# A change to a kernel

A Trainium2 kernel in Tile for eight cores. Each change is traced through the code before it is run; then its result is given, and at the end why.

## The inputs

From the reference program:

~~~python
kernel_name = 'mk_recurrent_d1_jaxref_r4_8e75fa'
~~~

The reference program's inputs, by name, type and shape, before any split over the cores:

~~~text
L0_attn_x: bfloat16 [8, 1024, 256]
L0_attn_Wq: bfloat16 [256, 256]
L0_attn_Wk: bfloat16 [256, 256]
L0_attn_Wv: bfloat16 [256, 256]
L0_attn_Wo: bfloat16 [256, 256]
L0_attn_rel_emb: bfloat16 [32, 16]
L0_ffn_router_weight: bfloat16 [8, 256]
L0_ffn_gate_up_proj: bfloat16 [8, 512, 256]
L0_ffn_down_proj: bfloat16 [8, 256, 256]
~~~

## The kernel

This version passes the check below.

~~~python
from contextlib import ExitStack
import numpy as np
import ml_dtypes
from math import log
import concourse.bass as bass
from concourse import mybir
F32 = mybir.dt.float32
BF = mybir.dt.bfloat16
I32 = mybir.dt.int32
U32 = mybir.dt.uint32
ACT = mybir.ActivationFunctionType
ALU = mybir.AluOpType
AX = mybir.AxisListType
BFN = ml_dtypes.bfloat16
S, D, H, HD, E, F = 1024, 256, 16, 16, 8, 256
NT = S // 128
NSL = 23
RW = 258
MESH = ("core_a", "core_b", "hbm")
GROUP = [list(range(8))]
def input_shard_spec():
    return {
        "L0_attn_x": (MESH, None, None),
        "L0_ffn_gate_up_proj": (MESH, None, None),
        "L0_ffn_down_proj": (MESH, None, None),
    }
def _rope_table():
    inv = 1.0 / 10000.0 ** (np.arange(0, HD, 2, dtype=np.float32) / HD)
    fr = np.outer(np.arange(S, dtype=np.float32), inv)
    emb = np.concatenate([fr, fr], -1)
    blk = np.concatenate([np.cos(emb).T, np.sin(emb).T], 0)
    return np.tile(blk, (4, 1)).astype(np.float32)
def _buckets():
    rp = np.arange(256)
    large = 16 + (np.log(np.maximum(rp.astype(np.float32), 1.0) / np.float32(16)) / np.float32(log(8)) * np.float32(16)).astype(np.int32)
    return np.where(rp < 16, rp, np.minimum(large, 31))
def _bias_onehot():
    b = _buckets()
    o = np.zeros((33, 384), np.float32)
    for j in range(383):
        d = j - 127
        if d < 0:
            o[32, j] = 1.0
        else:
            o[b[d], j] += 1.0
            o[31, j] -= 1.0
    return o
def _dupsum():
    r = np.arange(128)
    return ((r[:, None] // 32 == r[None] // 32) & (r[:, None] % 16 == r[None] % 16)).astype(np.float32)
def _bf_consts():
    i = np.eye(128, dtype=np.float32)
    u = np.triu(np.ones((128, 128), np.float32), 1)
    return np.concatenate([i, i[::-1], _dupsum(), u, np.ones((128, 128), np.float32)], 1).astype(BFN)
def _row_ids():
    t = np.arange(NT)[None, :, None] * 128 + np.arange(128)[:, None, None]
    return (t + 1024 * np.arange(2)[None, None, :]).astype(np.int32)
def _small_consts():
    e = np.arange(8, dtype=np.float32)
    t = np.arange(24, dtype=np.float32)
    return np.tile(np.concatenate([e, t])[None], (128, 1)).astype(np.float32)
def kernel(tc, ins, outs):
    nc = tc.nc
    x = ins["L0_attn_x"]
    out = outs[0]
    c_bf = nc.inline_tensor(_bf_consts(), name="c_bf")
    c_rope = nc.inline_tensor(_rope_table(), name="c_rope")
    c_oh = nc.inline_tensor(_bias_onehot().astype(BFN), name="c_bias_onehot")
    c_rid = nc.inline_tensor(_row_ids().reshape(128, 16), name="c_rid")
    c_sm = nc.inline_tensor(_small_consts(), name="c_small")
    eb_dram = nc.dram_tensor("eb_scratch", [16, 384], BF)
    xg_d = nc.dram_tensor("xg_scratch", [NSL * 128, RW], BF)
    y_d = nc.dram_tensor("y_scratch", [2 * S, D], BF)
    PE, AC, DV, PO, SP = (mybir.EngineType.PE, mybir.EngineType.Activation, mybir.EngineType.DVE, mybir.EngineType.Pool, mybir.EngineType.SP)
    with (
        tc.sbuf_pool(name="const", bufs=1) as cp,
        tc.sbuf_pool(name="keep", bufs=1) as kp,
        tc.sbuf_pool(name="tmp", bufs=2) as tp,
        tc.psum_pool(name="psS", bufs=2) as pS,
        tc.psum_pool(name="psA", bufs=1) as pA,
        tc.psum_pool(name="psM", bufs=3) as pM,
    ):
        def misc(dt=F32):
            t = pM.tile([128, 512], F32, tag="m")
            return t if dt == F32 else t[:].bitcast(BF)
        xb = kp.tile([128, NT, D], BF, name="xb")
        xr = x[0].rearrange("(t p) d -> p t d", p=128)
        cbf = cp.tile([128, 640], BF, name="cbf")
        ident, flip, dup, utri, ones = (cbf[:, i * 128:(i + 1) * 128] for i in range(5))
        wraw = {}
        for nm in ("Wq", "Wk", "Wv", "Wo"):
            wraw[nm] = cp.tile([128, 2, D], BF, name="w_" + nm)
        def loadw(eng, nm):
            eng.dma_start(out=wraw[nm][:], in_=ins["L0_attn_" + nm][:, :].rearrange("(b p) n -> p b n", p=128))
        gu = cp.tile([128, 4, D], BF, name="gu")
        dn = cp.tile([128, 2, F], BF, name="dn")
        rw = cp.tile([E, D], BF, name="rw")
        rope = [cp.tile([128, 512], F32, name="rope%d" % n) for n in range(2)]
        oh = cp.tile([33, 384], BF, name="oh")
        rel = cp.tile([33, H], BF, name="rel")
        sm = cp.tile([128, 32], F32, name="sm")
        rid = cp.tile([128, 16], I32, name="rid")
        fill = cp.tile([128, RW], BF, name="fill")
        xn = kp.tile([128, NT, 2, RW], BF, name="xn")
        KZ = [[kp.tile([128, 4, 512], BF, name="KZ%d%d" % (g, n)) for n in range(2)] for g in range(4)]
        xnT = [kp.tile([128, 2, 512], BF, name="xnT%d" % n) for n in range(2)]
        xnR = [kp.tile([128, 2, 512], BF, name="xnR%d" % n) for n in range(2)]
        QT = [[kp.tile([128, 512], BF, name="QT%d%d" % (g, n)) for n in range(2)] for g in range(4)]
        VA = [kp.tile([128, H, 17], BF, name="VA%d" % t) for t in range(NT)]
        EB = [kp.tile([128, 4, 256], BF, name="EB%d" % g) for g in range(4)]
        wall = kp.tile([128, 8, 1536], BF, name="wall", tag="big")
        wmine = kp.tile([128, 1536], BF, name="wmine")
        G = [kp.tile([128, D], F32, name="G%d" % t) for t in range(NT)]
        ctx = [kp.tile([128, 2, D], BF, name="ctx%d" % i) for i in range(4)]
        ymine = kp.tile([128, NT, D], BF, name="ymine")
        yy = kp.tile([128, 2, NT, D], BF, name="yy")
        mh = kp.tile([128, NT], F32, name="mh")
        nc.vector.memset(rel[:], -30000.0)
        nc.gpsimd.memset(mh[:], -0.5)
        nc.gpsimd.memset(fill[:], 2.0)
        nc.sync.dma_start(out=xb[:, 0:4, :], in_=xr[:, 0:4, :])
        nc.scalar.dma_start(out=cbf[:], in_=c_bf[:, :])
        loadw(nc.sync, "Wq")
        loadw(nc.scalar, "Wk")
        nc.sync.dma_start(out=rel[0:32, :], in_=ins["L0_attn_rel_emb"][:, :])
        nc.scalar.dma_start(out=oh[:], in_=c_oh[:, :])
        nc.scalar.dma_start(out=xb[:, 4:8, :], in_=xr[:, 4:8, :])
        nc.sync.dma_start(out=rope[0][:], in_=c_rope[:, 0:512])
        loadw(nc.scalar, "Wv")
        nc.sync.dma_start(out=rw[:], in_=ins["L0_ffn_router_weight"][:, :])
        nc.sync.dma_start(out=gu[:], in_=ins["L0_ffn_gate_up_proj"][0].rearrange("(b p) d -> p b d", p=128))
        nc.sync.dma_start(out=dn[:], in_=ins["L0_ffn_down_proj"][0].rearrange("(b p) d -> p b d", p=128))
        nc.sync.dma_start(out=sm[:], in_=c_sm[:, :])
        nc.sync.dma_start(out=rid[:], in_=c_rid[:, :])
        nc.sync.dma_start(out=xg_d[:, :].rearrange("(s p) d -> p s d", p=128), in_=fill[:].unsqueeze(1).to_broadcast([128, NSL, RW]))
        nc.vector.memset(KZ[0][0][:], 0.0)
        nc.vector.memset(KZ[1][0][:], 0.0)
        nc.gpsimd.memset(KZ[2][0][:].bitcast(F32), 0.0)
        nc.gpsimd.memset(KZ[3][0][:].bitcast(F32), 0.0)
        pb = misc()
        nc.tensor.matmul(pb[0:16, 0:384], lhsT=rel[:], rhs=oh[:], start=True, stop=True)
        eb0 = tp.tile([16, 384], BF, name="eb0", bufs=1)
        nc.scalar.activation(eb0[:], pb[0:16, 0:384], ACT.Exp)
        nc.scalar.dma_start(out=eb_dram[:, :], in_=eb0[:])
        def padded(nm):
            wp = cp.tile([128, 2, H, 4, 8], BF, name="p_" + nm)
            wv = wraw[nm][:].rearrange("p b (h u e) -> p b h u e", h=H, u=2)
            for b in range(2):
                nc.gpsimd.tensor_copy(wp[:, b, :, 0:2, :], wv[:, b])
                nc.gpsimd.tensor_scalar(wp[:, b, :, 2, :], wv[:, b, :, 1, :], -1.0, 0.0, ALU.mult, ALU.add)
                nc.gpsimd.tensor_copy(wp[:, b, :, 3, :], wv[:, b, :, 0, :])
            return wp[:].rearrange("p b h u e -> p b (h u e)")
        lnt = {}
        def ln_stats(hf):
            st = tp.tile([128, 4, 6], F32, name="st%d" % hf, bufs=1)
            mv = tp.tile([128, 4, 2], F32, name="mv%d" % hf, bufs=1)
            ve = tp.tile([128, 4], F32, name="ve%d" % hf, bufs=1)
            rstd = tp.tile([128, 4], F32, name="rstd%d" % hf, bufs=1)
            for i in range(4):
                nc.vector.bn_stats(st[:, i, :], xb[:, 4 * hf + i, :])
            for i in range(4):
                nc.vector.bn_aggr(mv[:, i, :], st[:, i, :])
            nc.vector.tensor_scalar(ve[:], mv[:, :, 1], 1e-5, None, ALU.add)
            nc.gpsimd.tensor_tensor(rstd[:], ve[:], mh[:, 0:4], ALU.pow)
            lnt[hf] = (mv, rstd)
        def ln_apply(hf):
            mv, rstd = lnt[hf]
            for i in range(4):
                t = 4 * hf + i
                nc.vector.tensor_scalar(xn[:, t, 0, 0:256], xb[:, t, :], mv[:, i, 0:1], rstd[:, i:i + 1], ALU.subtract, ALU.mult)
            for db in range(2):
                px = misc(BF)
                for i in range(4):
                    nc.tensor.transpose(px[:, i * 128:(i + 1) * 128], xn[:, 4 * hf + i, 0, db * 128:(db + 1) * 128], ident)
                nc.vector.tensor_copy(xnT[hf][:, db, :], px[:, 0:512])
            for db in range(2):
                nc.gpsimd.tensor_copy(xnR[hf][:, db, :].rearrange("p (t q) -> p t q", t=4), rev(xnT[hf][:, db, :]))
        def rev(ap):
            return bass.AP(ap.tensor, ap.offset + 127, [list(ap.ap[0]), [128, 4], [-1, 128]])
        def qk(g, n):
            pk = misc()
            for b in range(2):
                nc.tensor.matmul(pk[:], lhsT=wkp[:, b, g * 128:(g + 1) * 128], rhs=rev(xnT[n][:, b, :]), start=b == 0, stop=b == 1)
            ka = tp.tile([128, 512], BF, name="ka")
            nc.vector.tensor_tensor(ka[:].rearrange("p (t q) -> p t q", t=4), pk[:].rearrange("p (t q) -> p t q", t=4), rev(rope[n][:]), ALU.mult)
            pq = misc()
            for b in range(2):
                nc.tensor.matmul(pq[:], lhsT=wqp[:, b, g * 128:(g + 1) * 128], rhs=xnT[n][:, b, :], start=b == 0, stop=b == 1)
            nc.vector.scalar_tensor_tensor(QT[g][n][:], pq[:], 0.25, rope[n][:], ALU.mult, ALU.mult)
            yield
            pd = misc()
            nc.tensor.matmul(pd[:], lhsT=dup, rhs=ka[:], start=True, stop=True)
            if (g, n) == (0, 0):
                for j in range(4):
                    (nc.scalar.copy if j < 2 else nc.vector.tensor_copy)(KZ[g][n][32 * j:32 * j + 32, j, :], pd[32 * j:32 * j + 32, :])
            else:
                kd = tp.tile([128, 512], BF, name="kd")
                (nc.scalar.copy if n == 0 else nc.vector.tensor_copy)(kd[:], pd[:])
                for j in range(4):
                    nc.sync.dma_start(out=KZ[g][n][32 * j:32 * j + 32, j, :], in_=kd[32 * j:32 * j + 32, :])
            yield
        def vproj(t):
            pv = misc()
            for b in range(2):
                nc.tensor.matmul(pv[:, 0:256], lhsT=xnR[t // 4][:, b, (t % 4) * 128:(t % 4) * 128 + 128], rhs=wraw["Wv"][:, b, :], start=b == 0, stop=b == 1)
            (nc.scalar.copy if t < 4 else nc.vector.tensor_copy)(VA[t][:, :, 0:16], pv[:, 0:256].rearrange("p (h e) -> p h e", h=H))
        S_, A_ = {}, {}
        units = [(qb, g, kt) for g in range(4) for qb in (0, 1) for kt in range(2 * qb + 2)]
        units += [(qb, g, kt) for qb in (2, 3) for g in range(4) for kt in range(2 * qb + 2)]
        def geo(u):
            qb, g, kt = u
            q0 = max(kt * 128, qb * 256)
            return q0, qb * 256 + 256 - q0, q0 - kt * 128
        def scores(i):
            qb, g, kt = units[i]
            q0, w, c0 = geo(units[i])
            s = pS.tile([128, 4, 256], F32, tag="s")
            qo = q0 % 512
            for j in range(4):
                nc.tensor.matmul(s[:, j, 0:w], lhsT=KZ[g][kt // 4][:, j, (kt % 4) * 128:(kt % 4) * 128 + 128], rhs=QT[g][qb // 2][:, qo:qo + w], start=True, stop=True)
            S_[i] = s
        def expo(i):
            qb, g, kt = units[i]
            q0, w, c0 = geo(units[i])
            P = tp.tile([128, 4, 256], BF, tag="P", bufs=5)
            s = S_[i]
            nc.scalar.activation(P[:, :, 0:w], s[:, :, 0:w], ACT.Exp)
            S_[i] = P
        def nearby(i):
            qb, g, kt = units[i]
            q0, w, c0 = geo(units[i])
            P = S_[i]
            if c0 < 256:
                nw = min(256 - c0, w)
                nc.vector.tensor_tensor(P[:, :, 0:nw], P[:, :, 0:nw], EB[g][:, :, c0:c0 + nw], ALU.mult)
        def values(i):
            qb, g, kt = units[i]
            q0, w, c0 = geo(units[i])
            P = S_.pop(i)
            if kt == 0:
                A_[qb, g] = pA.tile([128, 2, 4, 17], F32, tag="acc", name="acc")
            acc = A_[qb, g]
            first = kt == 0
            for qt in range(2):
                qa = qb * 256 + qt * 128
                if qa < q0:
                    continue
                for j in range(4):
                    pvm = nc.tensor.matmul(acc[:, qt, j, :], lhsT=P[:, j, qa - q0: qa - q0 + 128], rhs=VA[kt][:, 4 * g + j, :], start=first, stop=(kt == qb * 2 + qt), skip_group_check=True)
                    first = False
            return pvm
        def norm(i):
            qb, g, kt = units[i]
            if kt != 2 * qb + 1:
                return
            av = tp.tile([128, 2, 4, 17], F32, tag="av")
            nc.vector.tensor_copy(av[:], A_.pop((qb, g))[:])
            rec = tp.tile([128, 2, 4], F32, tag="rec")
            nc.vector.reciprocal(rec[:], av[:, :, :, 16])
            (nc.gpsimd if qb == 2 else nc.vector).tensor_tensor(ctx[qb][:, :, 64 * g:64 * g + 64].rearrange("p t (j e) -> p t j e", j=4), av[:, :, :, 0:16], rec[:].unsqueeze(3).to_broadcast([128, 2, 4, 16]), ALU.mult)
        def final(t):
            qb, qt = t // 2, t % 2
            pcb = misc(BF)
            for b in range(2):
                nc.tensor.transpose(pcb[:, b * 128:(b + 1) * 128], ctx[qb][:, qt, b * 128:(b + 1) * 128], ident)
            yield
            cT = tp.tile([128, 2, 128], BF, tag="cT")
            nc.vector.tensor_copy(cT[:], pcb[:, 0:256].rearrange("p (b q) -> p b q", b=2))
            yield
            ps = misc()
            for b in range(2):
                nc.tensor.matmul(ps[:, 0:256], lhsT=cT[:, b, :], rhs=wraw["Wo"][:, b, :], start=b == 0, stop=b == 1)
            yield
            sg = tp.tile([128, 256], F32, tag="sgf")
            nc.vector.scalar_tensor_tensor(sg[:], ps[:, 0:256], 0.5, G[t][:], ALU.mult, ALU.mult)
            (nc.vector if qb == 3 else nc.gpsimd).tensor_tensor(ymine[:, t, :], sg[:], xb[:, t, :], ALU.add)
            yield
        def wtrans():
            for db in range(2):
                pt = misc(BF)
                for fb in range(4):
                    nc.tensor.transpose(pt[:, fb * 128:(fb + 1) * 128], gu[:, fb, db * 128:(db + 1) * 128], ident)
                nc.scalar.copy(wmine[:, db * 512:(db + 1) * 512], pt[:, 0:512])
            pt = misc(BF)
            for fb in range(2):
                for hb in range(2):
                    nc.tensor.transpose(pt[:, fb * 256 + hb * 128: fb * 256 + hb * 128 + 128], dn[:, hb, fb * 128:(fb + 1) * 128], ident)
            nc.scalar.copy(wmine[:, 1024:1536], pt[:, 0:512])
        r1 = lambda shape, dt, nm: tp.tile(shape, dt, name=nm, bufs=1)
        sidx = r1([128, 16], U32, "sidx")
        eti = r1([128, 24], I32, "eti")
        w1 = kp.tile([128, NT], F32, name="w1")
        w2 = kp.tile([128, NT], F32, name="w2")
        sm_one = kp.tile([128, E], F32, name="sm_one")
        nc.gpsimd.memset(sm_one[:], 1.0)
        def router():
            prt = misc(BF)
            rwT = tp.tile([128, 2, E], BF, name="rwT", bufs=1)
            for b in range(2):
                nc.tensor.transpose(prt[:, b * 8:b * 8 + 8], rw[:, b * 128:(b + 1) * 128], ident[0:8, 0:8])
            nc.vector.tensor_copy(rwT[:], prt[:, 0:16].rearrange("p (b e) -> p b e", b=2))
            plg = misc()
            for t in range(NT):
                for b in range(2):
                    nc.tensor.matmul(plg[:, t * 8:t * 8 + 8], lhsT=xnT[t // 4][:, b, (t % 4) * 128:(t % 4) * 128 + 128], rhs=rwT[:, b, :], start=b == 0, stop=b == 1)
            lg = r1([128, NT, E], F32, "lg")
            nc.vector.tensor_copy(lg[:], plg[:, 0:64].rearrange("p (t e) -> p t e", t=NT))
            srt = r1([128, NT, 8], F32, "srt")
            ix = r1([128, NT, 8], U32, "ix")
            for t in range(NT):
                nc.vector.max(srt[:, t, :], lg[:, t, :])
                nc.vector.max_index(ix[:, t, :], srt[:, t, :], lg[:, t, :])
            yield
            ixf = r1([128, NT, 2], F32, "ixf")
            nc.vector.tensor_copy(ixf[:], ix[:, :, 0:2])
            pick = r1([128, NT, 2, E], BF, "pick")
            nc.vector.tensor_tensor(pick[:].rearrange("p t k e -> p (t k) e"), ixf[:].rearrange("p t k -> p (t k)").unsqueeze(2).to_broadcast([128, 16, 8]),
                                    sm[:, 0:8].unsqueeze(1).to_broadcast([128, 16, 8]), ALU.is_equal)
            both = r1([128, NT, E], BF, "both")
            nc.vector.tensor_tensor(both[:], pick[:, :, 0, :], pick[:, :, 1, :], ALU.add)
            yield
            prk = misc()
            rk = prk[:, 0:72].rearrange("p (t e) -> p t e", e=8)
            nc.tensor.matmul(rk[:, 0:8, :], lhsT=utri, rhs=both[:], start=True, stop=False, skip_group_check=True)
            for t in range(NT):
                nc.tensor.matmul(rk[:, t + 1:9, :], lhsT=ones, rhs=both[:, t, :].unsqueeze(1).to_broadcast([128, 8 - t, E]), start=False, stop=t == NT - 1, skip_group_check=True)
            yield
            ni = r1([128, E], I32, "ni")
            nc.vector.tensor_scalar(ni[:], rk[:, 8, :], 127.0, None, ALU.add)
            ns = r1([128, E], I32, "ns")
            nc.vector.tensor_scalar(ns[:], ni[:], 7, None, ALU.logical_shift_right)
            nf = r1([128, E], F32, "nf")
            nc.vector.tensor_copy(nf[:], ns[:])
            end = r1([128, E], F32, "end")
            nc.vector.tensor_tensor_scan(end[:], sm_one[:], nf[:], 0.0, ALU.mult, ALU.add)
            beg = r1([128, E], F32, "beg")
            nc.vector.tensor_tensor(beg[:], end[:], nf[:], ALU.subtract)
            nc.vector.tensor_scalar(beg[:], beg[:], 128.0, None, ALU.mult)
            slot = r1([128, NT, E], F32, "slot")
            nc.vector.tensor_tensor(slot[:], rk[:, 0:8, :], beg[:].unsqueeze(1).to_broadcast([128, NT, E]), ALU.add)
            sel = r1([128, NT, 2, E], F32, "sel")
            nc.vector.tensor_tensor(sel[:], pick[:], slot[:].unsqueeze(2).to_broadcast([128, NT, 2, E]), ALU.mult)
            sid = r1([128, NT, 2], F32, "sid")
            nc.vector.tensor_reduce(sid[:], sel[:], AX.X, ALU.add)
            nc.vector.tensor_copy(sidx[:], sid[:].rearrange("p t k -> p (t k)"))
            yield
            cmpt = r1([128, 24, E], F32, "cmpt")
            nc.vector.tensor_tensor(cmpt[:], end[:].unsqueeze(1).to_broadcast([128, 24, E]), sm[:, 8:32].unsqueeze(2).to_broadcast([128, 24, E]), ALU.is_le)
            etf = r1([128, 24], F32, "etf")
            nc.vector.tensor_reduce(etf[:], cmpt[:], AX.X, ALU.add)
            nc.vector.tensor_scalar(eti[:], etf[:], 7.0, None, ALU.min)
            dd = r1([128, NT], F32, "dd")
            nc.vector.tensor_tensor(dd[:], srt[:, :, 1], srt[:, :, 0], ALU.subtract)
            ee = r1([128, NT], F32, "ee")
            nc.scalar.activation(ee[:], dd[:], ACT.Exp)
            wden = r1([128, NT], F32, "wden")
            nc.vector.tensor_scalar(wden[:], ee[:], 2.0, 2.0, ALU.mult, ALU.add)
            nc.vector.reciprocal(w1[:], wden[:])
            nc.vector.tensor_tensor(w2[:], w1[:], ee[:], ALU.mult)
        def scatter():
            scat = []
            for t in range(NT):
                for k in range(2):
                    i = nc.gpsimd.indirect_dma_start(
                        out=xg_d[:, :], out_offset=bass.IndirectOffsetOnAxis(ap=sidx[:, 2 * t + k:2 * t + k + 1], axis=0),
                        in_=xn[:, t, k, :], in_offset=None)
                    for p in scat:
                        tc.declare_no_dep(i.ins, p.ins, reason="slots are distinct")
                    scat.append(i)
            return scat[-1]
        xgs_, wst_, xgT_, pg_, hT_, py_ = {}, {}, {}, {}, {}, {}
        def moe_load(ti):
            if ti >= NSL:
                return
            if ti % 2 == 0:
                nn = min(2, NSL - ti)
                xgs = tp.tile([128, 2, RW], BF, tag="xgs", bufs=4)
                nc.sync.dma_start(out=xgs[:, 0:nn, :], in_=xg_d[128 * ti:128 * ti + 128 * nn, :].rearrange("(s p) d -> p s d", p=128))
                xgs_[ti // 2] = xgs
            wst = tp.tile([128, 1536], BF, tag="wst", bufs=4)
            er = nc.sync.value_load(eti[0:1, ti:ti + 1], min_val=0, max_val=7)
            nc.sync.dma_start(out=wst[:], in_=wall[:, bass.ds(er, 1), :].rearrange("p o f -> p (o f)"))
            wst_[ti] = wst
        def moe_xt(ti):
            if ti >= NSL:
                return
            nn = min(2, NSL - ti)
            pt = misc(BF)
            for i in range(nn):
                for db in range(2):
                    nc.tensor.transpose(pt[:, (2 * i + db) * 128:(2 * i + db) * 128 + 128], xgs_[ti // 2][:, i, db * 128:(db + 1) * 128], ident)
            xgT = tp.tile([128, 4, 128], BF, tag="xgT", bufs=2)
            nc.vector.tensor_copy(xgT[:, 0:2 * nn, :], pt[:, 0:256 * nn].rearrange("p (i q) -> p i q", q=128))
            xgT_[ti // 2] = xgT
        def moe_gu(ti):
            pg = misc()
            wst, xgT = wst_[ti], xgT_[ti // 2]
            for fb in range(4):
                for b in range(2):
                    nc.tensor.matmul(pg[:, fb * 128:(fb + 1) * 128], lhsT=wst[:, b * 512 + fb * 128: b * 512 + fb * 128 + 128], rhs=xgT[:, 2 * (ti % 2) + b, :], start=b == 0, stop=b == 1)
            th = tp.tile([128, 256], BF, tag="th", bufs=2)
            nc.scalar.activation(th[:], pg[:, 0:256], ACT.Tanh, scale=0.5)
            pg_[ti] = (pg, th)
        def moe_act(ti):
            pg, th = pg_.pop(ti)
            ga = tp.tile([128, 256], F32, tag="ga", bufs=2)
            nc.vector.scalar_tensor_tensor(ga[:], th[:], 1.0, pg[:, 0:256], ALU.add, ALU.mult)
            hT = tp.tile([128, 2, 128], BF, tag="hT", bufs=2)
            nc.vector.tensor_tensor(hT[:].rearrange("p b q -> p (b q)"), ga[:], pg[:, 256:512], ALU.mult)
            hT_[ti] = hT
        yscat = []
        def moe_down(ti):
            if ti % 2 == 0:
                py_[ti // 2] = misc()
            py = py_[ti // 2]
            hT, wst = hT_.pop(ti), wst_.pop(ti)
            o = 256 * (ti % 2)
            for fb in range(2):
                nc.tensor.matmul(py[:, o:o + 256], lhsT=hT[:, fb, :], rhs=wst[:, 1024 + fb * 256:1024 + fb * 256 + 256], start=fb == 0, stop=fb == 1)
        def moe_out(pr):
            nn = min(2, NSL - 2 * pr)
            ysb = tp.tile([128, 2, D], BF, tag="ysb", bufs=3)
            nc.vector.tensor_copy(ysb[:, 0:nn, :], py_.pop(pr)[:, 0:256 * nn].rearrange("p (i d) -> p i d", i=nn))
            for i in range(nn):
                w = nc.gpsimd.indirect_dma_start(
                    out=y_d[:, :], out_offset=bass.IndirectOffsetOnAxis(ap=xgs_[pr][:, i, 256:258].bitcast(U32), axis=0),
                    in_=ysb[:, i, :], in_offset=None, bounds_check=2 * S - 1, oob_is_err=False)
                for p in yscat:
                    tc.declare_no_dep(w.ins, p.ins, reason="rows are distinct")
                yscat.append(w)
        def readback():
            for t in range(0, NT, 2):
                for k in range(2):
                    nc.sync.dma_start(out=yy[:, k, t:t + 2], in_=y_d[k * S + t * 128:k * S + t * 128 + 256, :].rearrange("(t p) d -> p t d", p=128))
        z_ = {}
        def mix0(t):
            z1 = tp.tile([128, D], F32, tag="z1", bufs=3)
            nc.gpsimd.tensor_scalar(z1[:], yy[:, 0, t, :], w1[:, t:t + 1], 0.0, ALU.mult, ALU.add)
            z_[t] = z1
        def mix1(t):
            z = tp.tile([128, D], F32, tag="z", bufs=3)
            nc.vector.scalar_tensor_tensor(z[:], yy[:, 1, t, :], w2[:, t:t + 1], z_[t][:], ALU.mult, ALU.add)
            z_[t] = z
        def mixt(t):
            tz = tp.tile([128, D], F32, tag="tz", bufs=3)
            nc.scalar.activation(tz[:], z_[t][:], ACT.Tanh, scale=0.5)
            z_[t] = (z_[t], tz)
        def mix2(t):
            z, tz = z_.pop(t)
            nc.vector.scalar_tensor_tensor(G[t][:], tz[:], 1.0, z[:], ALU.add, ALU.mult)
        wqp = padded("Wq")
        ln_stats(0)
        wkp = padded("Wk")
        for g in range(4):
            nc.sync.dma_start(out=EB[g][:], in_=bass.AP(eb_dram, 384 * 4 * g, [[1, 128], [384, 4], [1, 256]]))
        nc.sync.dma_start(out=rope[1][:], in_=c_rope[:, 512:1024])
        loadw(nc.sync, "Wo")
        for t in range(NT):
            nc.gpsimd.memset(VA[t][:, :, 16:17], 1.0)
        def run(gen):
            for _ in gen:
                pass
        ln_apply(0)
        run(qk(0, 0))
        vproj(0)
        vproj(1)
        ln_stats(1)
        ln_apply(1)
        wtrans()
        with tc.collective(replica_groups=GROUP, shared_outs=[wall[:]], sems=1) as cc:
            (recv,) = cc.sems
            cc.remote_dma_broadcast_einops(wall[:], wmine[:], remote_sem=recv, repeat="R p f -> S p R f")
            for t in range(NT):
                nc.gpsimd.tensor_copy(xn[:, t, 1, 0:256], xn[:, t, 0, 0:256])
                nc.gpsimd.tensor_copy(xn[:, t, :, 256:258].bitcast(I32), rid[:, 2 * t:2 * t + 2].unsqueeze(2))
            run(router())
            last = scatter()
            with tc.issue_after(last.ins):
                cc.wait_inc(recv, 16, acquire=[wall[:]])
        for g in range(4):
            nc.gpsimd.memset(KZ[g][1][:].bitcast(F32), 0.0)
        N = len(units)
        HALF = 24
        gate = None
        for i in range(HALF):
            if i % 6 == 0 and i:
                run(qk(i // 6, 0))
            if i == 2:
                vproj(2)
                vproj(3)
            scores(i)
            expo(i)
            nearby(i)
            gate = values(i)
            norm(i)
        for g in range(4):
            vproj(4 + g)
            run(qk(g, 1))
        yall = kp.tile([128, 4, 8, 2 * D], BF, name="yall", tag="big")
        outv = out[:, :, :].rearrange("r (t p) d -> t p r d", p=128)
        ships = ExitStack()
        cc_ = []
        def ship(qb):
            if not cc_:
                cc_.append(ships.enter_context(tc.collective(replica_groups=GROUP, shared_outs=[yall[:]], sems=4)))
            cc_[0].remote_dma_broadcast_einops(yall[:, qb], ymine[:, 2 * qb:2 * qb + 2, :].rearrange("p t d -> p (t d)"), remote_sem=cc_[0].sems[qb], repeat="R p f -> S p R f")
        def land(qb):
            cc_[0].wait_inc(cc_[0].sems[qb], 16, acquire=[yall[:, qb]])
            for t in range(2):
                nc.sync.dma_start(out=outv[2 * qb + t], in_=yall[:, qb, :, t * D:(t + 1) * D])
        NP = (NSL + 1) // 2
        dv = {}
        def at(step, eng, f, *a):
            dv.setdefault((step, eng), []).append((f, a))
        def moe_down2(p):
            if 2 * p + 1 < NSL:
                moe_down(2 * p + 1)
        B0 = 0
        for p in range(NP):
            b = B0 + 2 * p
            at(b - 1, "pe", moe_xt, 2 * p)
            at(b - 3, "sp", moe_load, 2 * p)
            at(b - 2, "sp", moe_load, 2 * p + 1)
            at(b, "pe", moe_gu, 2 * p)
            at(b + 1, "dv", moe_act, 2 * p)
            at(b + 1, "pe2", moe_down, 2 * p)
            if 2 * p + 1 < NSL:
                at(b + 1, "pe", moe_gu, 2 * p + 1)
                at(b + 2, "dv", moe_act, 2 * p + 1)
                at(b + 2, "pe2", moe_down, 2 * p + 1)
            at(b + 3, "dv0", moe_out, p)
        b = B0 + 2 * NP + 2
        at(b, "sp", readback)
        m0 = b + 6
        for t in range(NT):
            at(m0 + t, "dv", mix0, t)
            at(m0 + t + 1, "dv", mix1, t)
            at(m0 + t + 1, "pe", mixt, t)
            at(m0 + t + 3, "dv", mix2, t)
        f0 = m0 + 3
        fin = {t: final(t) for t in range(NT)}
        for t in range(6):
            for k, e in enumerate(("pe", "dv", "pe", "dv")):
                at(f0 + t + (k + 1) // 2, e, next, fin[t])
            if t % 2:
                at(f0 + t + 4, "po", ship, t // 2)
                at(f0 + t + 9, "po", land, t // 2)
        def do(step, eng):
            for f, a in dv.get((step, eng), ()):
                f(*a)
        with tc.manual_schedule(engines={PE, AC, DV, PO, SP}):
            for st_ in range(-3, 0):
                for e in ("sp", "dv", "pe"):
                    do(st_, e)
            scores(HALF)
            M = N - HALF
            for k in range(M + 2):
                i = HALF + k
                do(k, "sp")
                if k + 1 < M:
                    scores(i + 1)
                do(k, "dv0")
                do(k, "dv")
                if k < M:
                    expo(i)
                do(k, "pe")
                if k >= 2:
                    values(i - 2)
                do(k, "pe2")
                if 1 <= k <= M:
                    nearby(i - 1)
                if k >= 2:
                    norm(i - 2)
                do(k, "po")
            last = max(q for q, _ in dv)
            for q in range(M + 2, last + 1):
                for e in ("sp", "dv", "pe", "po"):
                    do(q, e)
            for _ in range(4):
                for t in (6, 7):
                    next(fin[t])
            ship(3)
            land(3)
            ships.close()
~~~

## The check

Each version is built for the chip and then run in the instruction-level simulator with its race detector on. The run must end, and the outputs must be finite and agree with the reference within bounds. A version can fail by a data race, a semaphore race, a deadlock, NaN or inf, wrong values, a read of memory that it has not written, or a refusal by the build. The simulator fills memory that was never written with NaN and refuses most reads of bytes that still belong to an earlier tile. Tile gives a tile its slot at its first write; tiles of one tag take their slots in the order in which the code first writes them, while other ready work may be reordered; a deadlock over slots is found when the kernel is built. The race detector takes semaphore waits and drains, with what follows from them, as order. Queue order serves between TensorE's matmuls and transposes, except in the row-tile case below; on another engine it does not order a compute instruction's write after an earlier compute instruction's read, whatever the distance. It also counts as data races, when nothing orders them, two engines on one PSUM bank and 32-partition quadrant, reads included; two matmuls from different row tiles of one tiling mode into one bank and quadrant; and two Pool instructions in which different Q7 cores both read or both write the same 16 partitions, the cores being counted from each operand's start partition. A wait on an engine's compute instruction covers its earlier compute instructions. Most reads of SBUF or PSUM bytes last written under another tensor's name are refused, padding included.

## Change 1, to the kernel above

~~~diff
--- before.py
+++ after.py
@@ -222,7 +222,7 @@
         def expo(i):
             qb, g, kt = units[i]
             q0, w, c0 = geo(units[i])
-            P = tp.tile([128, 4, 256], BF, tag="P", bufs=5)
+            P = tp.tile([128, 4, 256], BF, tag="P", bufs=4)
             s = S_[i]
             nc.scalar.activation(P[:, :, 0:w], s[:, :, 0:w], ACT.Exp)
             S_[i] = P
@@ -369,14 +369,14 @@
                     scat.append(i)
             return scat[-1]
         xgs_, wst_, xgT_, pg_, hT_, py_ = {}, {}, {}, {}, {}, {}
+        def moe_rows(p):
+            nn = min(2, NSL - 2 * p)
+            xgs = tp.tile([128, 2, RW], BF, tag="xgs", bufs=4)
+            nc.sync.dma_start(out=xgs[:, 0:nn, :], in_=xg_d[256 * p:256 * p + 128 * nn, :].rearrange("(s p) d -> p s d", p=128))
+            xgs_[p] = xgs
         def moe_load(ti):
             if ti >= NSL:
                 return
-            if ti % 2 == 0:
-                nn = min(2, NSL - ti)
-                xgs = tp.tile([128, 2, RW], BF, tag="xgs", bufs=4)
-                nc.sync.dma_start(out=xgs[:, 0:nn, :], in_=xg_d[128 * ti:128 * ti + 128 * nn, :].rearrange("(s p) d -> p s d", p=128))
-                xgs_[ti // 2] = xgs
             wst = tp.tile([128, 1536], BF, tag="wst", bufs=4)
             er = nc.sync.value_load(eti[0:1, ti:ti + 1], min_val=0, max_val=7)
             nc.sync.dma_start(out=wst[:], in_=wall[:, bass.ds(er, 1), :].rearrange("p o f -> p (o f)"))
@@ -405,7 +405,7 @@
             pg, th = pg_.pop(ti)
             ga = tp.tile([128, 256], F32, tag="ga", bufs=2)
             nc.vector.scalar_tensor_tensor(ga[:], th[:], 1.0, pg[:, 0:256], ALU.add, ALU.mult)
-            hT = tp.tile([128, 2, 128], BF, tag="hT", bufs=2)
+            hT = tp.tile([128, 2, 128], BF, tag="hT", bufs=3)
             nc.vector.tensor_tensor(hT[:].rearrange("p b q -> p (b q)"), ga[:], pg[:, 256:512], ALU.mult)
             hT_[ti] = hT
         yscat = []
@@ -434,15 +434,15 @@
                     nc.sync.dma_start(out=yy[:, k, t:t + 2], in_=y_d[k * S + t * 128:k * S + t * 128 + 256, :].rearrange("(t p) d -> p t d", p=128))
         z_ = {}
         def mix0(t):
-            z1 = tp.tile([128, D], F32, tag="z1", bufs=3)
+            z1 = tp.tile([128, D], F32, tag="z1", bufs=4)
             nc.gpsimd.tensor_scalar(z1[:], yy[:, 0, t, :], w1[:, t:t + 1], 0.0, ALU.mult, ALU.add)
             z_[t] = z1
         def mix1(t):
-            z = tp.tile([128, D], F32, tag="z", bufs=3)
+            z = tp.tile([128, D], F32, tag="z", bufs=4)
             nc.vector.scalar_tensor_tensor(z[:], yy[:, 1, t, :], w2[:, t:t + 1], z_[t][:], ALU.mult, ALU.add)
             z_[t] = z
         def mixt(t):
-            tz = tp.tile([128, D], F32, tag="tz", bufs=3)
+            tz = tp.tile([128, D], F32, tag="tz", bufs=4)
             nc.scalar.activation(tz[:], z_[t][:], ACT.Tanh, scale=0.5)
             z_[t] = (z_[t], tz)
         def mix2(t):
@@ -493,6 +493,8 @@
             nearby(i)
             gate = values(i)
             norm(i)
+        for ti in range(4):
+            moe_load(ti)
         for g in range(4):
             vproj(4 + g)
             run(qk(g, 1))
@@ -519,32 +521,35 @@
         for p in range(NP):
             b = B0 + 2 * p
             at(b - 1, "pe", moe_xt, 2 * p)
-            at(b - 3, "sp", moe_load, 2 * p)
-            at(b - 2, "sp", moe_load, 2 * p + 1)
+            at(b - 3, "sp", moe_rows, p)
+            if p >= 2:
+                at(b - 2, "sp", moe_load, 2 * p)
+                at(b - 1, "sp", moe_load, 2 * p + 1)
             at(b, "pe", moe_gu, 2 * p)
             at(b + 1, "dv", moe_act, 2 * p)
-            at(b + 1, "pe2", moe_down, 2 * p)
+            at(b + 2, "pe2", moe_down, 2 * p)
             if 2 * p + 1 < NSL:
                 at(b + 1, "pe", moe_gu, 2 * p + 1)
                 at(b + 2, "dv", moe_act, 2 * p + 1)
-                at(b + 2, "pe2", moe_down, 2 * p + 1)
-            at(b + 3, "dv0", moe_out, p)
-        b = B0 + 2 * NP + 2
+                at(b + 3, "pe2", moe_down, 2 * p + 1)
+            at(b + 4, "dv0", moe_out, p)
+        b = B0 + 2 * NP + 3
         at(b, "sp", readback)
         m0 = b + 6
+        fin = {t: final(t) for t in range(NT)}
         for t in range(NT):
-            at(m0 + t, "dv", mix0, t)
-            at(m0 + t + 1, "dv", mix1, t)
-            at(m0 + t + 1, "pe", mixt, t)
-            at(m0 + t + 3, "dv", mix2, t)
-        f0 = m0 + 3
-        fin = {t: final(t) for t in range(NT)}
-        for t in range(6):
-            for k, e in enumerate(("pe", "dv", "pe", "dv")):
-                at(f0 + t + (k + 1) // 2, e, next, fin[t])
-            if t % 2:
-                at(f0 + t + 4, "po", ship, t // 2)
-                at(f0 + t + 9, "po", land, t // 2)
+            u = m0 + t // 2
+            at(u - 1, "dv", mix0, t)
+            at(u, "dv", mix1, t)
+            at(u, "pe", mixt, t)
+            at(u + 1, "dv", mix2, t)
+            if t < 6:
+                u += 1
+                for k, e in enumerate(("pe", "dv", "pe", "dv")):
+                    at(u + (k + 1) // 2, e, next, fin[t])
+                if t % 2:
+                    at(u + 3, "po", ship, t // 2)
+                    at(u + 9, "po", land, t // 2)
         def do(step, eng):
             for f, a in dv.get((step, eng), ()):
                 f(*a)
~~~

### Trace

1. The diff, in order.
 - `expo`: tag "P" goes from 5 to 4 buffers.
 - `moe_rows(p)` is split from `moe_load` (tag "xgs", 4 buffers); `moe_load` keeps only "wst" and the `eti` read.
 - "hT" goes from 2 to 3; "z1", "z" and "tz" from 3 to 4.
 - `moe_load(0..3)` moves ahead of the `qk(g, 1)` loop, outside `manual_schedule`.
 - `moe_rows` runs at b-3, loads with p>=2 at b-2 and b-1, `moe_down` at b+2 and b+3, `moe_out` at b+4, readback at 2·NP+3.
 - The mix and final steps run two token tiles per step; ship and land are re-timed.

2. SBUF space, with slots padded to 32 bytes.
 - Const pool: 18688.
 - Keep pool: KZ 32768, "big" at its maximum 32768 (`yall`), xn 8256, G, QT, EB and yy 8192 each, and the rest, giving 134592.
 - Tmp pool before: P 10240, wst 12288, xgs 4×1056, z1/z/tz 9216, router and others, giving 58016. The old total is 211296.
 - The change is -2048 (P) + 512 (hT) + 3072 (z1, z, tz) = +1536, so 212832.
 - The Trainium skill on SBUF gives about 208 KiB usable, 212992 bytes. It fits, with next to nothing to spare; cutting P is what makes it fit.

3. Are four P slots enough? At step k, `expo(i)` writes P(i) while `values(i - 2)` comes later in the step. P(i-1) and P(i-2) are live; P(i-4) was read by `values` at step k-2. Three are live, so four suffice.

4. Early loads: who writes `eti` and `wall`? `eti` comes from `run(router())`. `wall` is acquired by `cc.wait_inc(recv, 16, acquire=[wall[:]])`. Both precede the new `moe_load(ti)` lines in code, so dependency tracking orders them. SP may stand waiting there, but neither the broadcast nor the wait needs a later SP instruction. `yall` takes the slot of `wall` only at ship, step 37, while the last `wall` read is load 22 at step 20.

5. wst slots. Loads 0 to 3 fill four slots. Load 4 is at step 2 on "sp"; wst(0) is last read by `moe_down(0)` at step 2 on "pe2", later in code. Is that a cycle? SP stalls; PE must get through xt(0), gu(0), gu(1), xt(2) and gu(2), which need rows 0 and 1 (steps -3, -1) and wst 0 to 2. All were issued before load 4. In general load ti is at step ti-2 and down(ti-4) is at ti-2 as well. The old schedule had load 4 and down(0) both at step 1, the same relation. At the end, load 22 is at step 20; `moe_load(23)` returns. No cycle forms.

6. xgs: rows p is at 2p-3. xgs(p-4) is last read as scatter offsets in `moe_out(p-4)` at 2p-4, an earlier step. Last p=11 reads rows 2816 to 2943, inside 2944. For hT, act(ti) is at ti+1 and down(ti) at ti+2, so two are live.

7. PSUM tag "m", three banks, in the MoE part. First-write order for even b: pg(2p) at b, py(p-1) at b on pe2, pg(2p+1) then the xt tile at b+1, pg(2p+2) at b+2. `moe_out(p-1)` frees py(p-1) at b+2 on "dv0", before pg(2p+2). act(2p) frees pg(2p) at b+1 on "dv", before pg(2p+1). The maximum live is py, pg(2p+1), xt: three. For p=11 the odd half is absent; down is at 24 and out at 26. It closes.

8. PSUM tag "m" in the finals. m0=33, so t=0,1 have transposes at 34, cT copies at 35, Wo matmuls at 35 and the last DVE read at 36. Step 35 on "pe", by insertion: ps0, ps1, pcb2, pcb3. That is four tiles for three slots; pcb3 must wait for ps0's reader, `nc.vector.scalar_tensor_tensor(sg[:], ps[:, 0:256], ...)` at step 36. Is this a deadlock?

9. PE stalls at pcb3, holding back `values(57)`. DVE before the ps0 read: cT0 and cT1, mix2(2,3), mix1(4,5), then `nearby(58)`, then `norm(57)`. `nearby(58)` needs expo(58) of step 34. `norm` would need stalled PE work only when kt=7; units 56 to 63 are one group, so 57 has kt=1 and `norm` returns. The step 36 DVE list starts with the last `next` of t=0, ahead of cT2 and cT3. Thus ps0 is freed without pcb3 and PE resumes.

10. Again at step 36: ps2, ps3, pcb4, pcb5. pcb5 waits for the t=2 read, first on step 37's DVE list. Before it, norm(58) has kt=2 and returns; nearby(59) needs expo(59), whose P slot came from values(55) at step 33. sg(2) needs slot sg(0), freed by the Pool addition of t=0, behind mix0(6,7), whose z1 slots were freed by mix1(2,3) at step 34. cT slots (2) are freed by ps0 and ps1, ahead of pcb2 on PE. Step 37's list has ps4 and ps5 only. No wait loops back.

11. mix buffers: z1(4) is at step 34, z1(0) read at 33; z(4) at 35, z(0) read by mix2 at 34; tz(4) at 35 likewise. The generator gets pe 34, dv 35, pe 35, dv 36, and "dv" precedes "pe" within a step. G[0] is written by mix2 at 34, read at 36.

12. Readback is at 27, after the last `moe_out` at 26; `y_d` reads follow the scatters by tensor dependency. Ships at 37, 38, 39 follow the `ymine` writes of 36, 37, 38. Lands at 43, 44, 45 each wait their own semaphore for 16, and no wait value changed. t=6,7 finish after the loop; their mix2 is at 37.

13. Weighing: the riskiest new access is pcb3's (and pcb5's) fourth "m" tile. It is closed by the DVE order that puts `next(fin[0])` first at step 36 while `if kt != 2 * qb + 1: return` leaves `norm` empty there. Space is tight but sums within the limit. The forecast is a pass, with slot deadlock the main remaining risk and a space refusal next.

Verdict before the run: it passes the check (chance of passing: 80 in 100).

### Result

The version passed the check.

## Why change 1 passed

A near version deadlocked:

~~~text
concourse.bass_interp.DeadlockException: Deadlock detected!
Tile z_2458 (needed by I-2459, InstTensorScalarPtr from kernel.py::442) is waiting for a slot of tag 'z' (without tag= or offset=, a tile's tag is its name) of pool 'tmp' (bufs=3); all of that tag's slots are held by z_2428, z_2430, z_2456.
Tile z1_2500 (needed by I-2501, InstTensorScalarPtr from kernel.py::438) is waiting for a slot of tag 'z1' (without tag= or offset=, a tile's tag is its name) of pool 'tmp' (bufs=3); all of that tag's slots are held by z1_2434, z1_2460, z1_2462.
If the tiles on a line above must be live at the same time, raise bufs= for their tag or give some of them another tag.
[cut]
~~~

From that version to this one:

~~~diff
--- before.py
+++ after.py
@@ -223,5 +223,5 @@
             qb, g, kt = units[i]
             q0, w, c0 = geo(units[i])
-            P = tp.tile([128, 4, 256], BF, tag="P", bufs=5)
+            P = tp.tile([128, 4, 256], BF, tag="P", bufs=4)
             s = S_[i]
             nc.scalar.activation(P[:, :, 0:w], s[:, :, 0:w], ACT.Exp)
@@ -435,13 +435,13 @@
         z_ = {}
         def mix0(t):
-            z1 = tp.tile([128, D], F32, tag="z1", bufs=3)
+            z1 = tp.tile([128, D], F32, tag="z1", bufs=4)
             nc.gpsimd.tensor_scalar(z1[:], yy[:, 0, t, :], w1[:, t:t + 1], 0.0, ALU.mult, ALU.add)
             z_[t] = z1
         def mix1(t):
-            z = tp.tile([128, D], F32, tag="z", bufs=3)
+            z = tp.tile([128, D], F32, tag="z", bufs=4)
             nc.vector.scalar_tensor_tensor(z[:], yy[:, 1, t, :], w2[:, t:t + 1], z_[t][:], ALU.mult, ALU.add)
             z_[t] = z
         def mixt(t):
-            tz = tp.tile([128, D], F32, tag="tz", bufs=3)
+            tz = tp.tile([128, D], F32, tag="tz", bufs=4)
             nc.scalar.activation(tz[:], z_[t][:], ACT.Tanh, scale=0.5)
             z_[t] = (z_[t], tz)
@@ -543,5 +543,5 @@
             at(u, "dv", mix1, t)
             at(u, "pe", mixt, t)
-            at(u + 2, "dv", mix2, t)
+            at(u + 1, "dv", mix2, t)
             if t < 6:
                 u += 1
~~~

The pass most easily breaks in the paired mix schedule, where two token tiles now enter per step. In the near version `at(u + 2, "dv", mix2, t)` with `bufs=3` put the last readers of z(0) and z(1), their `mix2`, after the writes of z(2) and z(3) on the same in-order vector engine. The second of those writes found three live tiles and waited for a `mix2` queued behind it.

The message fits: z_2458 lacks a slot held by z_2428, z_2430 and z_2456, likely tokens 0, 1 and 2. z1_2500 is a consequence: z1_2434, likely token 3's, stays held because its `mix1` is the blocked one. The rule, from the message and code: inside `manual_schedule`, a tag's live tiles may not exceed `bufs` when the freeing read is issued later on the same listed engine.

Now `at(u + 1, "dv", mix2, t)` is inserted before the next pair's `mix1`, since the lists fill in order of t. At step 34 the order is mix2(0), mix2(1), mix1(2), mix1(3), so z(0) and z(1) have had their last read before z(2) is written, and no more than two z tiles are live. By hand, `bufs=4` alone would also have closed this cycle: four live at step 34, with the old pair's `mix2` first at 35. Either edit alone is not run.

The trace in hindsight. The forecast was right. Step 11 decided it: z(4) is written at 35, after mix2(0) at 34. Steps 8 to 10 rightly closed the other risk, the four "m" tiles against three slots at 35 and 36. No conclusion is found false, but steps 9 and 10 are wrong that `nearby(58)` and `nearby(59)` need their `expo`: these units have kt=2 and kt=3, so c0 is 512 and 384, `if c0 < 256` skips the multiply, and neither issues an instruction. That only removes a wait the steps allowed for. The recount gives m0=33, ships at 37, 38 and 39, lands at 43, 44 and 45, and a space total of 212832 bytes against about 208 KiB. The pass settles the doubts about slot deadlock and space at build time; it settles nothing on the chip.

To carry over. When a staged schedule starts feeding two tiles per step, count each tag's live tiles at every write, and check that the freeing read precedes it on that engine's queue or, if it is on another engine, waits for nothing behind the write.
